# Four-layer graph network with edge messages, attention, normalisation and residual updates

A Trainium2 kernel in raw Bass, and a series of changes to it. Each change is traced through the code, then its result is given.

For each of four layers the kernel walks CH chunks of K = 13 edge tiles, in two buffers `b`, and then runs a stage over the nodes. SP loads row indices, edge features and marks; gpsimd gathers the indexed rows into `G` by K indirect DMAs per chunk; the tensor engine turns the membership matrices, forms products and sums messages into windows. The scalar engine copies PSUM results and applies activations, and the vector engine builds membership, messages, segment maxima and the window accumulators in `acc`. Semaphores order everything: DMA semaphores rise by 16 per transfer, and the chunk counters, which SP raises to 1 at the start, are awaited at `past(l, c)` or `gpast(l, c)`.

## The inputs

The reference program's inputs, by name, type and shape:

~~~text
x: float32 [6250, 128]
src: int32 [206250]
dst: int32 [206250]
edge_attr_64: float32 [206250, 64]
L0_gnn_W1: float32 [320, 128]
L0_gnn_b1: float32 [128]
L0_gnn_W2: float32 [128, 128]
L0_gnn_b2: float32 [128]
L0_gnn_U1: float32 [256, 128]
L0_gnn_c1: float32 [128]
L0_gnn_U2: float32 [128, 128]
L0_gnn_c2: float32 [128]
L0_gnn_gamma: float32 [128]
L0_gnn_beta: float32 [128]
L1_gnn_W: float32 [128, 128]
L1_gnn_att_src: float32 [4, 32]
L1_gnn_att_dst: float32 [4, 32]
L1_gnn_gat_bias: float32 [128]
L1_gnn_skip_W: float32 [128, 128]
L1_gnn_skip_b: float32 [128]
L1_gnn_ln_g: float32 [128]
L1_gnn_ln_b: float32 [128]
L2_gnn_W_src: float32 [128, 128]
L2_gnn_b_src: float32 [128]
L2_gnn_W_dst: float32 [128, 128]
L2_gnn_b_dst: float32 [128]
L2_gnn_W_val: float32 [128, 128]
L2_gnn_b_val: float32 [128]
L2_gnn_attn_l: float32 [4, 32]
L2_gnn_attn_r: float32 [4, 32]
L3_gnn_W: float32 [128, 128]
L3_gnn_att_src: float32 [8, 16]
L3_gnn_att_dst: float32 [8, 16]
L3_gnn_bias: float32 [128]
L3_gnn_gamma: float32 [128]
L3_gnn_beta: float32 [128]
~~~

## The kernel

This version passes the check below. Parts that the changes do not touch are left out, as marked.

~~~python
import concourse.bass as bass
from concourse import mybir
from contextlib import ExitStack
def gnn_program(nc, A, out):
    fp32 = mybir.dt.float32
    i32 = mybir.dt.int32
    ALU = mybir.AluOpType
    ACT = mybir.ActivationFunctionType
    AX = mybir.AxisListType
    P = 128
    N = out.shape[0]
    ED = A["edge_attr_64"].shape[0]
    K = A["src"].shape[2]
    CH = A["src"].shape[0]
    TILES = K * CH
    PAIRS = CH // 2
    GR = -(-K // 2)
    NP = A["x_cols"].shape[1]
    Q = 4
    BLK = Q * P
    NS = NP // BLK
    H, F = 8, 16
    FW = F + 1
    MW = H * FW
    SW = MW + H
    RW = SW + H
    JH = H * K
    S1 = K + 1
    NB = N // 64 + 1
    NBLK = -(-N // P)
    QN = [min(Q, NBLK - Q * s) for s in range(NS)]
    BATCH = [(0, 4), (4, 8), (8, 12), (12, K)]
    HALF = 8
    PARTED = [(0, 6), (6, 11), (11, K)]
    BIG = float(2 ** 100)
    SLOPE = 0.2
    EPS_LN = 1e-5
    PIECES = 4
    PIECE = TILES // PIECES
    JOIN = 2 * H * S1 + 2 * JH
    ctx = ExitStack()
    with ctx:
        def sb(name, shape, dt=fp32):
            return ctx.enter_context(nc.sbuf_tensor(name, shape, dt))
        counters = []
        def sem(name, counter=False):
            s = ctx.enter_context(nc.semaphore(name))
            if counter:
                counters.append(s)
            return s
        def chunk_sem(name):
            return sem(name, counter=True)
        def dram(name, shape, dt=fp32):
            return nc.dram_tensor(name, shape, dt, kind="Internal").ap()
        rows = [dram("rows0", (NP, P))] + [dram(f"rows{l}", (NBLK * P, SW)) for l in (1, 2, 3)]
        xrows = [A["x_rows"]] + [dram(f"xrows{l}", (NBLK * P, P)) for l in (1, 2)]
        marks_all = dram("marks_all", (TILES, 3 * P))
        flags = dram("flags", (NBLK, P))
        joins_all = dram("joins_all", (CH, JOIN))
        acc = sb("acc", [P, NB + 2, SW])
        xT = sb("xT", [P, NP])
        G = sb("G", [P, 2, K, SW])
        msg = sb("msg", [P, 2, K, SW])
        memb = sb("memb", [P, 2, K * P])
        membT = sb("membT", [P, K, P])
        rel = sb("rel", [P, TILES])
        jtab = sb("jtab", [1, CH * GR], i32)
        idx = sb("idx", [P, 2, K], i32)
        EF = HALF * P
        shared = sb("shared", [P, NB * P + 2 * EF])
        btab = shared[:, 0:NB * P].rearrange("p (j f) -> p j f", j=NB)
        ef = shared[:, NB * P:NB * P + 2 * EF].rearrange("p (b n) -> p b n", b=2)
        taken = [0]
        def part(n):
            o = taken[0]
            taken[0] += n
            return shared[:, o:o + n]
        adt = part((NB + 2) * H).rearrange("p (j h) -> p j h", h=H)
        adz = part(GR * (JH + K - 1)).rearrange("p (g c) -> p g c", g=GR)
        marks = part(2 * 3 * P).rearrange("p (b n) -> p b n", b=2)
        join = part(2 * JOIN).rearrange("p (b n) -> p b n", b=2)
# ... lines 82 to 92 left out
        counts = part(3 * NBLK).rearrange("p (m j) -> p m j", m=3)
        counts_t = part(P)
        some_at = taken[0]
        some_row = part(NBLK * P)
        s_agg = part(2 * BLK).rearrange("p (r n) -> p r n", r=2)
        s_hid = part(2 * BLK).rearrange("p (r n) -> p r n", r=2)
        assert taken[0] <= NB * P + 2 * EF
        taken[0] = some_at
        NH = NBLK * H
        zsum = part(NH)
        em = part(3 * NH).rearrange("p (m n) -> p m n", m=3)
        sel = part(2 * NH).rearrange("p (m n) -> p m n", m=2)
        own_rows = part(3 * Q * MW).rearrange("p (r q n) -> p r q n", r=3, q=Q)
        assert taken[0] <= NB * P + 2 * EF
        scratch = msg[:, :, :, :].rearrange("p b k n -> p (b k n)")
        gflat = G[:, :, :, :].rearrange("p b k n -> p (b k n)")
        mflat = memb[:, :, :].rearrange("p b n -> p (b n)")
        tflat = membT[:, :, :].rearrange("p k n -> p (k n)")
        def ring(flat, at, count, width=BLK):
            return flat[:, at:at + count * width].rearrange("p (r n) -> p r n", r=count)
        s_r, s_t = (ring(gflat, 2 * k * BLK, 2) for k in range(2))
        tab = ring(scratch, 0, 2, Q * RW).rearrange("p r (q n) -> p r q n", q=Q)
        s_new = ring(scratch, 2 * Q * RW, 3)
        s_x, s_base = ring(mflat, 0, 3), ring(mflat, 3 * BLK, 2)
        s_xb = ring(tflat, 0, 3)
        assert 2 * Q * RW + 3 * BLK <= 2 * K * SW and 5 * BLK <= 2 * K * P and 3 * BLK <= K * P
        def rowsof(a):
            return a.rearrange("p (q f) -> p q f", f=P)
        stats = sb("stats", [P, Q, 6])
        mv = sb("mv", [P, 2, 2, Q, 2])
        varn = sb("varn", [P, 2, 2, Q])
        rstd = sb("rstd", [P, 2, 2, Q])
        shift = sb("shift", [P, 2, 2, Q])
# ... lines 126 to 144 left out
        COL = {n: k for k, n in enumerate(
# ... lines 146 to 148 left out
        REP = ["L0_gnn_gamma", "L1_gnn_ln_g", "L0_gnn_c2", "L1_gnn_gat_bias", "L0_gnn_beta", "L1_gnn_ln_b"]
        cols = sb("cols", [P, len(COL)])
        def col(name):
            return cols[:, COL[name]:COL[name] + 1]
        acc_flat = acc[:, :, :].rearrange("p w n -> p (w n)")
        TE = K * P + 1
# ... lines 155 to 157 left out
        TO = 2 * TE + 3 * K * P
        t_dst = acc_flat[:, TO:TO + TILES].bitcast(i32)
        TJ = TO + TILES
        t_join = acc_flat[0:CH, TJ:TJ + JOIN]
        t_small = acc_flat[0:CH, TJ + JOIN:TJ + JOIN + 8 * S1].rearrange("p (m k) -> p m k", m=8)
        TW = TJ + JOIN + 8 * S1
        t_skip = acc_flat[:, TW:TW + P]
        SO = 4 * BLK
# ... lines 166 to 172 left out
        ps = ctx.enter_context(nc.psum_tensor("ps", [P, 8, BLK], fp32))
# ... lines 174 to 180 left out
        ps_wgt = ps[:, 7, 0:JH]
        ps_max = ps[:, 7, P:P + JH]
        ps_iota = ps[:, 7, 3 * P:4 * P]
        n_aggT, n_hidden, n_update, n_turned = (ps[:, k, :] for k in range(4))
        n_tab = [ps[:, 4 + k, 0:2 * RW] for k in range(2)]
        n_some = ps[0:NBLK, 4, 0:P]
        n_weighed, n_y_rows, f_relu_rows = ps[:, 0:2, :], ps[:, 6:8, :], ps[:, 4:6, :]
        loaded = sem("inputs_loaded")
        first_loaded = sem("first_inputs_loaded")
        x_loaded = [sem(f"features_loaded{k}") for k in range(4)]
        row0_stored = [sem(f"first_rows_stored{k}") for k in range(4)]
        gather_paced = sem("gather_paced")
        built = sem("constants_built")
        cleared = sem("weights_cleared")
        targets_in = sem("targets_loaded")
        step = sem("vector_setup_step")
        setup_pe = sem("setup_products_ready")
        setup_copied = sem("setup_products_copied")
        tables_in = sem("edge_tables_stored")
        row0_out, row0_ready = sem("first_rows_multiplied"), sem("first_rows_ready")
        btab_out, btab_ready = sem("target_halves_multiplied"), sem("target_halves_ready")
        acc_clear = sem("accumulators_cleared")
        iota_kept = sem("counts_kept")
        adz_clear = sem("padded_scores_cleared")
        gathered = [[sem(f"gathered_l{l}_{b}") for b in range(2)] for l in range(4)]
        idx_loaded = [sem(f"indices_loaded{b}") for b in range(2)]
        ef_loaded = [sem(f"edge_features_loaded{b}") for b in range(2)]
        marks_loaded = [sem(f"marks_loaded{b}") for b in range(2)]
        memb_ready = chunk_sem("membership_ready")
        turned = [chunk_sem(f"membership_turned{j}") for j in range(4)]
        turned_kept = [chunk_sem(f"membership_turned_kept{j}") for j in range(4)]
        messages = chunk_sem("messages_ready")
        summed = [chunk_sem(f"window_sums_of_part{p}_ready") for p in range(3)]
        added = [chunk_sem(f"window_sums_added{g}") for g in range(GR)]
        pre_ready = [chunk_sem(f"preactivation_ready{j}") for j in range(4)]
        pre_added = [chunk_sem(f"preactivation_added{j}") for j in range(4)]
        hidden = [chunk_sem(f"hidden_ready{j}") for j in range(4)]
# ... lines 218 to 252 left out
        CHUNK_ROWS = [slice(0, CH // 16 * 16), slice(CH // 16 * 16, CH)]
        N_LOADS = 16 + len(COL) + len(REP)
        N_BUILT = 10
        XP = [0, 1, 4, 8, NS]
        STEP_TABLES, STEP_ATT = 14, 15
        INNER, OUTER = 2 * NS, 3 * NS
        SLOTS = range(-3, NS + 4)
        PART = 4
        def at(t, late):
            return t - late if 0 <= t - late < NS else None
        def cols_of(s):
            return slice(s * BLK, s * BLK + QN[s] * P)
        def even(s, a, b):
            return acc[:, 8 * s + 1:8 * s + 2 * QN[s]:2, a:b]
        def odd_low(s, a, b):
            return acc[0:64, 8 * s:8 * s + 2 * QN[s] - 1:2, a:b]
        def odd_high(s, a, b):
            return acc[64:P, 8 * s + 2:8 * s + 2 * QN[s] + 1:2, a:b]
        PARTS = [(0, PART * Q), (PART * Q, NBLK)]
        def shares(m, s):
            return sel[:, m, s * Q * H:(s * Q + QN[s]) * H].rearrange("p (q h) -> p q h", h=H)
        def ring_uses(g, count):
            return g // count
        def past(l, c):
            return 2 + CH * l + c
        def gpast(l, c):
            return 2 + CH * (l - 1) + c
        @block.sync
        def _(sp):
            n_in = [0]
            def load(dst, src, s=loaded):
                sp.dma_start(dst, src).then_inc(s, 16)
                n_in[0] += s is loaded
# ... lines 286 to 292 left out
            def load_indices(l, c, b):
                sp.dma_start(idx[:, b, :], A["src"][bass.ds(c, 1), :, :]
                             .rearrange("o p k -> p (o k)")).then_inc(idx_loaded[b], 16)
            def load_edge_features(c, b):
                t0 = c * (K * P)
                sp.dma_start(ef[0:ED, b, :], A["edge_attr_64"][:, bass.ds(t0, EF)]).then_inc(ef_loaded[b], 16)
                sp.dma_start(ef[ED:2 * ED, b, 0:K * P - EF],
                             A["edge_attr_64"][:, bass.ds(t0 + EF, K * P - EF)]).then_inc(ef_loaded[b], 16)
            for b in range(2):
                load_indices(0, b, b)
            for counter in counters:
                sp.sem_inc(counter, 1)
            def store_first(s):
                sp.wait_ge(row0_ready, s + 1)
                sp.dma_start(rows[0][s * BLK:(s + 1) * BLK, :].rearrange("(q p) c -> p q c", p=P),
                             rowsof(scratch[:, (s % 4) * BLK:(s % 4 + 1) * BLK])).then_inc(row0_stored[s % 4], 16)
# ... lines 309 to 335 left out
                for d in CHUNK_ROWS:
                    sp.dma_start(marks_all.rearrange("(c k) (m n) -> m c k n", k=K, m=3)[m, d],
                                 t_marks[d, m, :].rearrange("c (k n) -> c k n", k=K)).then_inc(tables_in, 16)
            for d in CHUNK_ROWS:
                sp.dma_start(joins_all[d], t_join[d]).then_inc(tables_in, 16)
            def load_marks(l, c, b):
                sp.dma_start(marks[0:JH, b, :], marks_all[bass.ds(c * K, K), :].unsqueeze(0)
                             .to_broadcast([H, K, 3 * P])).then_inc(marks_loaded[b], 16)
                sp.dma_start(join[0:1, b, :], joins_all[bass.ds(c, 1), :]).then_inc(marks_loaded[b], 16)
            def edges(l, c, b, h, last=False):
                if last:
                    return
                sp.wait_ge(gathered[l][b], 16 * K * (h + 1))
                load_indices(l, c + 2, b)
                if l == 0:
                    sp.wait_ge(pre_ready[3], past(0, c))
                    load_edge_features(c + 2, b)
                else:
                    sp.wait_ge(max_ready, gpast(l, c))
                    sp.wait_ge(maxf_ready, gpast(l, c))
                    sp.wait_ge(carry_ready, gpast(l, c))
                    load_marks(l, c + 2, b)
            def load_rows(l, s):
                g = NS * l + s
                n, r = QN[s], g % 3
# ... lines 361 to 372 left out
            def store_features(l, s):
                g = NS * l + s
                n, r = QN[s], g % 3
                sp.wait_ge(n_xnew, g + 1)
                sp.dma_start(xrows[l + 1][s * BLK:s * BLK + n * P, :].rearrange("(q p) c -> p q c", p=P),
                             rowsof(s_new[:, r, 0:n * P])).then_inc(xnew_stored[r], 16)
            def store_table(l, s):
                g = NS * l + s
                n, r = QN[s], g % 2
                sp.wait_ge(n_tab_in, g + 1)
                sp.dma_start(rows[l + 1][s * BLK:s * BLK + n * P, :].rearrange("(q p) c -> p q c", p=P),
                             tab[:, r, 0:n, 0:SW]).then_inc(stored[r], 16)
            def node_stage(l):
# ... lines 386 to 388 left out
                else:
                    for r in range(3):
                        sp.wait_ge(xnew_stored[r], 16 * len(range(r, NS * l, 3)))
                if l == 1:
                    for r in range(2):
                        sp.wait_ge(stored[r], 16 * len(range(r, NS, 2)))
                for s in range(3):
                    load_rows(l, s)
# ... lines 397 to 414 left out
            for l in range(4):
                if l:
                    node_stage(l - 1)
                edges(l, 0, 0, 0)
                with sp.Fori(0, PAIRS - 2) as i:
                    edges(l, 2 * i + 1, 1, i)
                    edges(l, 2 * i + 2, 0, i + 1)
                edges(l, CH - 3, 1, PAIRS - 2)
            for s in range(NS):
                left = min(BLK, N - s * BLK)
# ... lines 425 to 432 left out
            for r in range(3):
                sp.wait_ge(xnew_stored[r], 16 * len(range(r, INNER + NS, 3)))
        @block.gpsimd
        def _(pool):
            nc.gpsimd.memset(ones[:, :], 1.0).then_inc(built, 1)
            nc.gpsimd.iota(iota[:, :], [[1, P]], base=0, channel_multiplier=0,
                           allow_small_or_imprecise_dtypes=True).then_inc(built, 1)
            nc.gpsimd.memset(wext[:, :, :], 0.0)
            nc.gpsimd.memset(t_bias, 0.0).then_inc(built, 1)
            pool.wait_ge(built, 3)
            nc.gpsimd.memset(t_bias[:, :, 0:MW].rearrange("p l (h f) -> p l h f", h=H)[:, :, :, F], 1.0).then_inc(built, 1)
            pool.wait_ge(built, 4)
            pool.sem_inc(cleared, 1)
            nc.gpsimd.affine_select(out=ident[:, :], in_=ones[:, :], compare_op=ALU.is_equal, fill=0.0, base=0,
                                    pattern=[[-1, P]], channel_multiplier=1).then_inc(built, 1)
            nc.gpsimd.affine_select(out=head8[:, :], in_=ones[:, 0:H], compare_op=ALU.is_ge, fill=0.0,
                                    base=0, pattern=[[-F, H]], channel_multiplier=1).then_inc(built, 1)
            pool.wait_ge(built, 6)
            nc.gpsimd.affine_select(out=head8[:, :], in_=head8[:, :], compare_op=ALU.is_ge, fill=0.0,
                                    base=F - 1, pattern=[[F, H]], channel_multiplier=-1).then_inc(built, 1)
            nc.gpsimd.affine_select(out=head4[:, :].rearrange("p (a b) -> p a b", b=2), in_=ones[:, 0:H]
                                    .rearrange("p (a b) -> p a b", b=2), compare_op=ALU.is_ge, fill=0.0,
                                    base=0, pattern=[[-2 * F, H // 2], [0, 2]], channel_multiplier=1).then_inc(built, 1)
            pool.wait_ge(built, 8)
            nc.gpsimd.affine_select(out=head4[:, :].rearrange("p (a b) -> p a b", b=2), in_=head4[:, :]
                                    .rearrange("p (a b) -> p a b", b=2), compare_op=ALU.is_ge, fill=0.0,
                                    base=2 * F - 1, pattern=[[2 * F, H // 2], [0, 2]],
                                    channel_multiplier=-1).then_inc(built, 1)
            nc.gpsimd.memset(minus_half[:, :], -0.5).then_inc(built, 1)
            def edges(l, c, b, h, early=False):
                pool.wait_ge(idx_loaded[b], 16 * (PAIRS * l + h + 1))
                if not early:
                    pool.wait_ge(messages, past(l, c - 2))
                pool.sem_inc(gather_paced, 1)
                for t in range(K):
                    nc.gpsimd.indirect_dma_start(
                        G[:, b, t, 0:rows[l].shape[1]], None, rows[l],
                        bass.IndirectOffsetOnAxis(idx[:, b, t:t + 1], 0)).then_inc(gathered[l][b], 16)
            def base_rows(l, s):
                g = NS * l + s
                n, x = QN[s], g % 3
                pool.wait_ge(x_in[x], 16 * (ring_uses(g, 3) + 1))
                if s >= 2:
                    pool.wait_ge(n_var[0], g - 1)
                if l == 0:
                    nc.gpsimd.tensor_tensor(rowsof(s_base[:, g % 2, 0:n * P]), rowsof(s_x[:, x, 0:n * P]),
                                            reps[:, 2, :].unsqueeze(1).to_broadcast([P, n, P]), ALU.add).then_inc(n_base, 1)
                else:
                    pool.wait_ge(own_in[x], 16 * (len([k for k in range(NS, g) if k % 3 == x]) + 1))
                    pool.wait_ge(n_sel, 1 if s < PART else 2)
                    nc.gpsimd.tensor_tensor(
                        s_base[:, g % 2, 0:n * P].rearrange("p (q h f) -> p q h f", q=n, h=H),
                        own_rows[:, x, 0:n, :].rearrange("p q (h f) -> p q h f", h=H)[:, :, :, 0:F],
                        shares(0, s).unsqueeze(3).to_broadcast([P, n, H, F]), ALU.mult).then_inc(n_base, 1)
            def residual_rows(l, s):
                g = NS * l + s
                n, x = QN[s], g % 3
                if s >= 2:
                    pool.wait_ge(n_agg, NS * l + min(s + 2, NS))
                if s >= 3:
                    pool.wait_ge(n_var[1], g - 2)
                nc.gpsimd.tensor_tensor(rowsof(s_xb[:, x, 0:n * P]), rowsof(s_x[:, x, 0:n * P]),
                                        reps[:, 4 + l, :].unsqueeze(1).to_broadcast([P, n, P]), ALU.add).then_inc(n_xb, 1)
            def power(k, l, s):
                g = NS * l + s
                pool.wait_ge(n_var[k], g + 1)
                if s >= 2:
                    pool.wait_ge((n_y, n_xnew)[k], g - 1)
                n = QN[s]
                nc.gpsimd.tensor_tensor(rstd[:, k, g % 2, 0:n], varn[:, k, g % 2, 0:n], minus_half[:, 0:n],
                                        ALU.pow).then_inc(n_rstd[k], 1)
            def node_stage(l):
# ... lines 505 to 517 left out
            for l in range(4):
                if l:
                    pool.wait_ge(summed[2], past(l - 1, CH - 1))
                    node_stage(l - 1)
                    for r in range(2):
                        pool.wait_ge(stored[r], 16 * len(range(r, NS * l, 2)))
                    for r in range(3):
                        pool.wait_ge(xnew_stored[r], 16 * len(range(r, NS * min(l, 2), 3)))
                else:
                    for k in range(4):
                        pool.wait_ge(row0_stored[k], 16 * len(range(k, NS, 4)))
                for b in range(2):
                    edges(l, b, b, 0, early=True)
                with pool.Fori(0, PAIRS - 1) as i:
                    for b in range(2):
                        edges(l, 2 * i + 2 + b, b, i + 1)
            pool.wait_ge(bn_var, 1)
            nc.gpsimd.tensor_tensor(bnsc[:, 0:1], bnsc[:, 0:1], minus_half[:, 0:1], ALU.pow).then_inc(bn_rstd, 1)
            for s in range(NS):
                n = QN[s]
                pool.wait_ge(n_var[0], INNER + s + 1)
                if s >= 2:
                    pool.wait_ge(n_xnew, OUTER + s - 1)
                nc.gpsimd.tensor_tensor(rstd[:, 0, s % 2, 0:n], varn[:, 0, s % 2, 0:n], minus_half[:, 0:n],
                                        ALU.pow).then_inc(n_rstd[0], 1)
        @block.tensor
        def _(pe):
# ... lines 545 to 600 left out
            def window_numbers(c):
                return nc.values_load_multi_w_load_instructions(
                    jtab[0:1, bass.ds(c * GR, GR)], engines=(pe.engine,), min_val=0, max_val=NB - 1,
                    skip_runtime_bounds_check_because="targets are node numbers")[1]
            def pre(c, b, j, win):
# ... lines 606 to 610 left out
                for k in range(*BATCH[j]):
                    o = ps_pre[j % 2][:, (k - BATCH[j][0]) * P:(k - BATCH[j][0] + 1) * P]
                    mm(o, membT[:, k, :], btab[:, bass.ds(win[k // 2], 1), :].rearrange("p o f -> p (o f)"),
                       start=True, stop=False)
                    h = k // HALF
                    last = mm(o, ef[:, b, (k - h * HALF) * P:(k - h * HALF + 1) * P], w1e[:, h, :], start=False, stop=True)
                last.then_inc(pre_ready[j], 1)
            def mlp(c, b, h, ahead=True):
                win = window_numbers(c)
                pe.wait_ge(ef_loaded[b], 32 * (h + 1))
                pre(c, b, 0, win)
                pre(c, b, 1, win)
                if ahead:
                    turn(0, c + 1, 1 - b, (0, 1))
                pre(c, b, 2, win)
                if ahead:
                    turn(0, c + 1, 1 - b, (2,))
                pre(c, b, 3, win)
                if ahead:
                    turn(0, c + 1, 1 - b, (3,))
                sums(0, c, b, P + 1, None)
            def target_scores(l, c, b, k0, k1):
# ... lines 633 to 637 left out
                for k in range(k0, k1):
                    last = mm(ps_sc[b][0:JH, :], adz[:, k // 2, K - 1 - k:K - 1 - k + JH], membT[:, k, :],
                              start=k == 0, stop=False)
                if k1 == K:
                    last.then_inc(dst_done, 1)
            def attention(l, c, b, ahead=True):
                pe.wait_ge(sc_kept, gpast(l, c))
                mm(ps_sc[b][0:JH, :], sflat[:, :], ident[:, :], start=False, stop=True).then_inc(sc_ready, 1)
                if ahead:
                    turn(l, c + 1, 1 - b, (0, 1))
                pe.wait_ge(seg_all, gpast(l, c))
                for w, e, s in ((0, P - 1, 1), (1, 0, 0)):
                    last = mm(ps_run[:, w * H * S1:(w + 1) * H * S1].rearrange("p (h k) -> p h k", h=H)[:, :, s:s + K],
                              segm[0:JH, e:e + 1], ident[0:JH, 0:JH].rearrange("p (h k) -> p h k", h=H),
                              start=True, stop=True)
                last.then_inc(ends_out, 1)
                if ahead:
                    turn(l, c + 1, 1 - b, (2, 3))
                pe.wait_ge(run_kept, gpast(l, c))
                pe.wait_ge(carry_ready, gpast(l, c))
                for w in range(2):
                    last = mm(ps_col[0:JH, w:w + 1], carry[0:1, w * JH:(w + 1) * JH], ones[0:1, 0:1],
                              start=True, stop=True)
                last.then_inc(carry_out, 1)
                if ahead:
                    pe.wait_ge(sc_copied, gpast(l, c))
                    target_scores(l, c + 1, 1 - b, 0, 8)
                if l == 1:
                    pe.wait_ge(maxf_ready, gpast(l, c))
                    nc.tensor.transpose(ps_max, maxf[0:JH, :], ident[0:JH, 0:JH]).then_inc(maxf_turned, 1)
                pe.wait_ge(wgt_ready, gpast(l, c))
                nc.tensor.transpose(ps_wgt, wgt[0:JH, :], ident[0:JH, 0:JH]).then_inc(wgt_turned, 1)
                if ahead:
                    target_scores(l, c + 1, 1 - b, 8, K)
                pe.wait_ge(fac_less, gpast(l, c))
                mm(ps_fac, memb[0:1, b, 0:P], factor[0:1, 2 * H:4 * H], start=True, stop=True).then_inc(fac_out, 1)
                pe.wait_ge(messages, past(l, c))
                if l == 1:
                    pe.wait_ge(maxf_kept, gpast(l, c))
                sums(l, c, b, SW if l == 1 else MW, None)
            def edges(l, c, b, h, ahead=True):
                if l == 0:
                    mlp(c, b, h, ahead)
                else:
                    attention(l, c, b, ahead)
# ... lines 683 to 754 left out
            for l in range(4):
# ... lines 756 to 765 left out
                edges(l, 0, 0, 0)
                with pe.Fori(0, PAIRS - 1) as i:
                    edges(l, 2 * i + 1, 1, i)
                    edges(l, 2 * i + 2, 0, i + 1)
                edges(l, CH - 1, 1, PAIRS - 1, ahead=False)
            for s in range(NS):
                pe.wait_ge(b_feat, s + 1)
# ... lines 773 to 787 left out
        def _(act):
            def copy(dst, src):
                return nc.scalar.activation(dst, src, ACT.Copy)
# ... lines 791 to 794 left out
            for k in range(NBLK // 4 + 1):
# ... lines 796 to 802 left out
                copy(btab[0:64, 2 * (j + first) - 1:2 * (j + m) - 2:2, :], src[0:64, first:m, :]).then_inc(btab_ready, 1)
            def keep_turned(l, c, j):
                act.wait_ge(turned[j], past(l, c))
                if l == 0:
                    act.wait_ge(pre_ready[j], past(l, c - 1))
                k0, k1 = BATCH[j]
                copy(membT[:, k0:k1, :], ps_mT[j % 2][:, 0:(k1 - k0) * P].rearrange("p (k n) -> p k n", k=k1 - k0)
                     ).then_inc(turned_kept[j], 1)
            def window_numbers(c):
                return nc.values_load_multi_w_load_instructions(
                    jtab[0:1, bass.ds(c * GR, GR)], engines=(act.engine,), min_val=0, max_val=NB - 1,
                    skip_runtime_bounds_check_because="targets are node numbers")[1]
            def pad_scores(l, c):
                win = window_numbers(c)
                act.wait_ge(dst_done, gpast(l, c - 1))
                for g in range(GR):
                    last = copy(adz[:, g, K - 1:K - 1 + JH].rearrange("p (h k) -> p h k", k=K)[:, :, 0],
                                adt[:, bass.ds(win[g] + 1, 1), :].rearrange("p o h -> p (o h)"))
                last.then_inc(adz_ready, 1)
            def relu(c, b, j):
                act.wait_ge(pre_added[j], past(0, c))
                m = msg[:, b, BATCH[j][0]:BATCH[j][1], 0:P]
                nc.scalar.activation(m, m, ACT.Relu).then_inc(hidden[j], 1)
            def mlp(c, b, ahead=True):
                for j in range(4):
                    relu(c, b, j)
                    if ahead and j == 1:
                        keep_turned(0, c + 1, 0)
                        keep_turned(0, c + 1, 1)
                    if ahead and j > 1:
                        keep_turned(0, c + 1, j)
            def attention(l, c, b, h, ahead=True):
                act.wait_ge(gathered[l][b], 16 * K * (h + 1))
                copy(sflat[:, :].rearrange("p (h k) -> p h k", h=H),
                     G[:, b, :, MW:SW].rearrange("p k h -> p h k")).then_inc(sc_kept, 1)
                if ahead:
                    pad_scores(l, c + 1)
                act.wait_ge(seg_fwd, gpast(l, c))
                copy(pair_sm[0:JH, 0:P], ps_sc[b][0:JH, :]).then_inc(sc_copied, 1)
                if ahead:
                    keep_turned(l, c + 1, 0)
                    keep_turned(l, c + 1, 1)
                act.wait_ge(fac_diff, gpast(l, c))
                nc.scalar.activation(factor[0:1, 2 * H:3 * H], factor[0:1, 2 * H:3 * H], ACT.Exp).then_inc(fac_exp, 1)
                if ahead:
                    keep_turned(l, c + 1, 2)
                if l == 1:
                    act.wait_ge(maxf_turned, gpast(l, c))
                    copy(msg[:, b, :, MW:SW].rearrange("p k h -> p h k"),
                         ps_max.rearrange("p (h k) -> p h k", h=H)).then_inc(maxf_kept, 1)
                act.wait_ge(diff_ready, gpast(l, c))
                nc.scalar.activation(wgt[0:JH, :], diff[0:JH, :], ACT.Exp).then_inc(wgt_ready, 1)
                if ahead:
                    keep_turned(l, c + 1, 3)
            def edges(l, c, b, h, ahead=True):
                if l == 0:
                    mlp(c, b, ahead)
                else:
                    attention(l, c, b, h, ahead)
            def normalise(dst, src, k, r, n, signal):
                for q in range(n):
                    f = slice(q * P, (q + 1) * P)
                    last = nc.scalar.activation(dst[:, f], src[:, f], ACT.Identity, bias=shift[:, k, r, q:q + 1],
                                                scale=rstd[:, k, r, q:q + 1])
                last.then_inc(signal, 1)
            def keep_means(s):
                act.wait_ge(n_aggT_out, s + 1)
                if s >= 2:
                    act.wait_ge(n_hid_out, s - 1)
                n = QN[s] * P
                copy(s_agg[:, s % 2, 0:n], n_aggT[:, 0:n]).then_inc(n_aggT_in, 1)
# ... lines 874 to 880 left out
            def inner(l, s):
                g = NS * l + s
                act.wait_ge(n_shift[0], g + 1)
                if s >= 2:
                    act.wait_ge(n_var[1], g - 1)
                normalise(n_y_rows[:, g % 2, :], s_r[:, g % 2, :], 0, g % 2, QN[s], n_y)
# ... lines 887 to 894 left out
            def keep_rows(l, s):
                g = NS * l + s
                act.wait_ge(n_newT, g + 1)
                copy(xT[:, cols_of(s)], n_turned[:, 0:QN[s] * P]).then_inc(n_kept, 1)
# ... lines 899 to 908 left out
            def own_weights(part):
                j0, j1 = PARTS[part]
                act.wait_ge(n_dm, part + 1)
                e = sel[:, :, j0 * H:j1 * H]
                nc.scalar.activation(e, e, ACT.Exp).then_inc(n_w, 1)
# ... lines 914 to 937 left out
                    s = at(t, 1)
                    if s is not None:
                        keep_rows(l, s)
            for l in range(4):
                if l:
                    act.wait_ge(added[GR - 1], past(l - 1, CH - 1))
                    node_stage(l - 1)
                    act.wait_ge(n_adt, NS * l)
                    act.wait_ge(adz_clear, l)
                if l:
                    pad_scores(l, 0)
                for j in range(4):
                    keep_turned(l, 0, j)
                edges(l, 0, 0, 0)
                with act.Fori(0, PAIRS - 1) as i:
                    edges(l, 2 * i + 1, 1, i)
                    edges(l, 2 * i + 2, 0, i + 1)
                edges(l, CH - 1, 1, PAIRS - 1, ahead=False)
            for s in range(NS):
                act.wait_ge(n_newT, OUTER + s + 1)
                n = QN[s] * P
                nc.scalar.activation(acc_flat[:, s * BLK:s * BLK + n], n_turned[:, 0:n], ACT.Identity,
                                     bias=col("L3_gnn_bias")).then_inc(b_in, 1)
            act.wait_ge(bn_ready, 1)
            def batch_normalise(s):
                if s >= 2:
                    act.wait_ge(f_res, s - 1)
                n = QN[s] * P
                nc.scalar.activation(f_relu_rows[:, s % 2, 0:n], acc_flat[:, s * BLK:s * BLK + n], ACT.Relu, bias=bnsc[:, 1:2],
                                     scale=bnsc[:, 0:1]).then_inc(f_relu, 1)
# ... lines 968 to 981 left out
        def _(dve):
# ... lines 983 to 985 left out
            def link(ins):
                done[0] += 1
                ins.then_inc(step, 1)
                dve.wait_ge(step, done[0])
# ... lines 990 to 1006 left out
            def make_membership(l, c, b):
                for p in range(3):
                    k0, k1 = PARTED[p]
                    n = k1 - k0
                    r = rel[:, bass.ds(c * K + k0, n)].unsqueeze(2).to_broadcast([P, n, P])
                    w = ps_iota.unsqueeze(1).to_broadcast([P, n, P])
                    dve.wait_ge(summed[p], past(l, c - 2))
# ... lines 1014 to 1021 left out
            def tables():
# ... lines 1023 to 1032 left out
                first, last = by_tile[:, :, 0], by_tile[:, :, P - 1]
                before = t_flt[:, 0:1]
                cont, single, both, back = (t_small[:, m, 0:K] for m in (2, 3, 4, 5))
                nxt = t_small[:, 6, 0:K]
                tt(cont[:, 0:1], first[:, 0:1], before, ALU.is_equal)
                nc.vector.memset(nxt, 0.0)
                tt(single, first, last, ALU.is_equal)
# ... lines 1040 to 1060 left out
            def window_numbers(c):
                return nc.values_load_multi_w_load_instructions(
                    jtab[0:1, bass.ds(c * GR, GR)], engines=(dve.engine,), min_val=0, max_val=NB - 1,
                    skip_runtime_bounds_check_because="targets are node numbers")[1]
            def keep_factor(l, c):
                dve.wait_ge(fac_out, gpast(l, c))
                ts(fspread[:, :], ps_fac, 1.0, None, ALU.add).then_inc(fac_spread, 1)
            def rescale(l, c, win):
                dve.wait_ge(fac_spread, gpast(l, c))
                two = acc[:, bass.ds(win[0], 2), :]
                dve.wait_ge(added[GR - 1], past(l, c - 1))
                if l == 1:
# ... lines 1073 to 1075 left out
            def add_sums(l, c, win, g0, g1):
                width = (P + 1, SW, MW, MW)[l]
                for g in range(g0, g1):
                    if g == 0 and l:
                        dve.wait_ge(fac_used, gpast(l, c))
                    else:
                        dve.wait_ge(added[g - 1], past(l, c) if g else past(l, c - 1))
                    a = acc[:, bass.ds(win[g] + 1, 1), 0:width].rearrange("p o n -> p (o n)")
                    tt(a, a, ps_sum[g][:, 0:width], ALU.add).then_inc(added[g], 1)
            def mlp(c, b, h, prev=True, ahead=True):
                if ahead:
                    make_membership(0, c + 1, 1 - b)
                if prev:
                    win = window_numbers(c - 1)
                    dve.wait_ge(summed[2], past(0, c - 1))
                    add_sums(0, c - 1, win, 0, GR)
                dve.wait_ge(gathered[0][b], 16 * K * (h + 1))
                for j in range(4):
                    k0, k1 = BATCH[j]
                    dve.wait_ge(pre_ready[j], past(0, c))
                    o = tt(msg[:, b, k0:k1, 0:P], G[:, b, k0:k1, 0:P],
                           ps_pre[j % 2][:, 0:(k1 - k0) * P].rearrange("p (k f) -> p k f", k=k1 - k0),
                           ALU.add)
                    o.then_inc(pre_added[j], 1)
                dve.wait_ge(pre_added[3], past(0, c))
                dve.sem_inc(messages, 1)
            def hk(a):
                return a.rearrange("p (h k) -> p h k", h=H)
            def attention(l, c, b, h, prev=True, ahead=True):
# ... lines 1105 to 1107 left out
                sm = segm[0:JH, :]
                dve.wait_ge(marks_loaded[b], 32 * (PAIRS * (l - 1) + h + 1))
                dve.wait_ge(sc_ready, gpast(l, c))
                scan(sm, brk, ps_sc[b][0:JH, :], -BIG, ALU.add, ALU.max).then_inc(seg_fwd, 1)
# ... lines 1112 to 1121 left out
                HS = H * S1
# ... lines 1123 to 1158 left out
                else:
                    dve.sem_inc(maxf_ready, 1)
                dve.wait_ge(sc_copied, gpast(l, c))
                both = pair_sm[0:JH, :]
# ... lines 1163 to 1174 left out
            def edges(l, c, b, h, prev=True, ahead=True):
                if l == 0:
                    mlp(c, b, h, prev, ahead)
                else:
                    attention(l, c, b, h, prev, ahead)
# ... lines 1180 to 1190 left out
            def then(ins):
                count[0] += 1
                ins.then_inc(nvec, 1)
                dve.wait_ge(nvec, count[0])
# ... lines 1195 to 1202 left out
            def shifts(k, r, n, ready, value, signal):
                dve.wait_ge(ready, value)
                stt(shift[:, k, r, 0:n], mv[:, k, r, 0:n, 0], -1.0, rstd[:, k, r, 0:n], ALU.mult,
                    ALU.mult).then_inc(signal, 1)
            def of_heads(a, n=F):
                return a.rearrange("p q (h f) -> p q h f", h=H)[:, :, :, 0:n]
            def all_sums(dst, a, j0, j1, step=1):
                def cols_at(p0, p1, i):
                    v = acc[p0:p1, 2 * j0 + i:2 * j1 + i - 1:2, :]
                    return v[:, :, a] if step == 1 else v[:, :, 0:MW].rearrange("p j (h f) -> p j h f", h=H)[:, :, :, a]
                tt(dst[0:64], cols_at(0, 64, 1), cols_at(0, 64, 0), ALU.add)
                then(tt(dst[64:P], cols_at(64, P, 1), cols_at(64, P, 2), ALU.add))
            def both_halves(s, a, b):
                e = even(s, a, b)
                tt(e[0:64], e[0:64], odd_low(s, a, b), ALU.add)
                then(tt(e[64:P], e[64:P], odd_high(s, a, b), ALU.add))
                return e
            def by_head(a):
                return a.rearrange("p (j h) -> p j h", h=H)
# ... lines 1222 to 1263 left out
            def weighed(e, w, dst=None):
                n = w.shape[1]
                f = of_heads(e)
                return tt(f if dst is None else dst, f, w.unsqueeze(3).to_broadcast([P, n, H, F]), ALU.mult)
            def wide(a, n):
                return a.rearrange("p (q h f) -> p q h f", q=n, h=H)
            def weights_of(s):
                return zsum[:, s * Q * H:(s * Q + QN[s]) * H].rearrange("p (q h) -> p q h", h=H)
            def means(s):
                e = both_halves(s, 0, P)
                inv = counts[:, 1, s * Q:s * Q + QN[s]].unsqueeze(2).to_broadcast([P, QN[s], P])
                tt(e, e, inv, ALU.mult).then_inc(n_agg, 1)
            def shared_sums(s):
                g = NS + s
                weighed(both_halves(s, 0, MW), shares(1, s), wide(n_weighed[:, g % 2, 0:QN[s] * P], QN[s])).then_inc(n_agg, 1)
# ... lines 1279 to 1309 left out
            def value_sums(s):
                g = NS * 2 + s
                weighed(both_halves(s, 0, MW), weights_of(s), wide(n_weighed[:, g % 2, 0:QN[s] * P], QN[s])).then_inc(n_agg, 1)
# ... lines 1313 to 1370 left out
            for l in range(4):
# ... lines 1372 to 1377 left out
                if l == 0:
# ... lines 1379 to 1383 left out
                    for k in range(4):
                        dve.wait_ge(row0_stored[k], 16 * len(range(k, NS, 4)))
                    link(nc.vector.memset(msg[:, :, :, P:P + 1], 1.0))
                    dve.wait_ge(built, N_BUILT)
# ... lines 1388 to 1398 left out
                if l:
                    edges(l, 0, 0, 0, prev=False)
                with dve.Fori(0, PAIRS - 1) as i:
                    edges(l, 2 * i + 1, 1, i)
                    edges(l, 2 * i + 2, 0, i + 1)
                edges(l, CH - 1, 1, PAIRS - 1, ahead=False)
                finish_edges(l)
            inverse_weights(1e-16, 1e-30, 0)
# ... lines 1407 to 1442 left out
def _lay(a, pad, value):
    import numpy as np
    return np.pad(a, [(0, pad)] + [(0, 0)] * (a.ndim - 1), constant_values=value)
def kernel(**inputs):
# ... lines 1447 to 1449 left out
    P, K = 128, 13
# ... lines 1451 to 1471 left out
    rows = dst.reshape(chunks, K * P)
    before = np.concatenate([np.full((1, 1), -1, rows.dtype), rows[:-1, -1:]])
    arrays["dst_rows"] = np.ascontiguousarray(np.concatenate([before, rows], axis=1))
    arrays["edge_attr_64"] = np.ascontiguousarray(_lay(a["edge_attr_64"], pad, 0).T)
    nc = bacc.Bacc("TRN2", target_bir_lowering=False, num_devices=1, dynamic_dma_scratch_size=8192)
    aps, fed = {}, {}
    for name, v in arrays.items():
        aps[name] = nc.dram_tensor(f"in_{name}", v.shape, mybir.dt.from_np(v.dtype), kind="ExternalInput").ap()
        fed[f"in_{name}"] = v
    out = nc.dram_tensor("out", (n, P), mybir.dt.float32, kind="ExternalOutput").ap()
# ... lines 1482 to 1485 left out
~~~

## The check

Each version is built for the chip and then run in the instruction-level simulator with its race detector on. The run must end, and the outputs must be finite and agree with the reference within bounds. A version can fail by a data race (a PSUM bank conflict among them), a semaphore race, a deadlock, NaN or inf, wrong values, a read of memory that it has not written, or a refusal by the build. The simulator fills memory that was never written with NaN and refuses most reads of bytes that still belong to an earlier tile.

## Change 1, to the kernel above

~~~diff
--- before.py
+++ after.py
@@ -66,6 +66,7 @@
         rel = sb("rel", [P, TILES])
         jtab = sb("jtab", [1, CH * GR], i32)
         idx = sb("idx", [P, 2, K], i32)
+        spacer = sb("spacer", [1, 256])
         EF = HALF * P
         shared = sb("shared", [P, NB * P + 2 * EF])
         btab = shared[:, 0:NB * P].rearrange("p (j f) -> p j f", j=NB)
@@ -190,6 +191,7 @@
         x_loaded = [sem(f"features_loaded{k}") for k in range(4)]
         row0_stored = [sem(f"first_rows_stored{k}") for k in range(4)]
         gather_paced = sem("gather_paced")
+        spaced = sem("gather_spaced")
         built = sem("constants_built")
         cleared = sem("weights_cleared")
         targets_in = sem("targets_loaded")
@@ -202,7 +204,7 @@
         acc_clear = sem("accumulators_cleared")
         iota_kept = sem("counts_kept")
         adz_clear = sem("padded_scores_cleared")
-        gathered = [[sem(f"gathered_l{l}_{b}") for b in range(2)] for l in range(4)]
+        gathered = [[sem(f"rows_gathered{m}_{b}") for b in range(2)] for m in range(2)]
         idx_loaded = [sem(f"indices_loaded{b}") for b in range(2)]
         ef_loaded = [sem(f"edge_features_loaded{b}") for b in range(2)]
         marks_loaded = [sem(f"marks_loaded{b}") for b in range(2)]
@@ -345,7 +347,7 @@
             def edges(l, c, b, h, last=False):
                 if last:
                     return
-                sp.wait_ge(gathered[l][b], 16 * K * (h + 1))
+                sp.wait_ge(gathered[l // 2][b], 16 * K * (PAIRS * (l % 2) + h + 1))
                 load_indices(l, c + 2, b)
                 if l == 0:
                     sp.wait_ge(pre_ready[3], past(0, c))
@@ -465,9 +467,13 @@
                     pool.wait_ge(messages, past(l, c - 2))
                 pool.sem_inc(gather_paced, 1)
                 for t in range(K):
+                    if t:
+                        nc.gpsimd.memset(spacer[:, :], 0.0).then_inc(spaced, 1)
+                        pool.wait_ge(spaced, (K - 1) * (CH * l + c) + t)
+                        pool.sem_inc(gather_paced, 1)
                     nc.gpsimd.indirect_dma_start(
                         G[:, b, t, 0:rows[l].shape[1]], None, rows[l],
-                        bass.IndirectOffsetOnAxis(idx[:, b, t:t + 1], 0)).then_inc(gathered[l][b], 16)
+                        bass.IndirectOffsetOnAxis(idx[:, b, t:t + 1], 0)).then_inc(gathered[l // 2][b], 16)
             def base_rows(l, s):
                 g = NS * l + s
                 n, x = QN[s], g % 3
@@ -832,7 +838,7 @@
                     if ahead and j > 1:
                         keep_turned(0, c + 1, j)
             def attention(l, c, b, h, ahead=True):
-                act.wait_ge(gathered[l][b], 16 * K * (h + 1))
+                act.wait_ge(gathered[l // 2][b], 16 * K * (PAIRS * (l % 2) + h + 1))
                 copy(sflat[:, :].rearrange("p (h k) -> p h k", h=H),
                      G[:, b, :, MW:SW].rearrange("p k h -> p h k")).then_inc(sc_kept, 1)
                 if ahead:
~~~

The change puts a semaphore-tracked memset of a new `spacer` between consecutive row gathers of a chunk, and lets two layers share each pair of `gathered` semaphores. Two things are to be checked: whether every wait on `gathered`, the one in the vector engine's `mlp` included, stands for all K gathers of its chunk, and whether each `spaced` target equals the memsets issued by then.

Pool issues K = 13 gathers per chunk, each adding 16 to `gathered[l // 2][b]`, and serves PAIRS chunks per layer and buffer. Chunk `h` therefore starts from 16 * K * (PAIRS * (l % 2) + h) and ends 16 * K higher, which is what the SP and ACT waits ask for. The line `dve.wait_ge(gathered[0][b], 16 * K * (h + 1))` runs in `mlp`, for l = 0 only, where `l // 2` and `l % 2` are both 0. Later gathers cannot supply a missing share: within a layer they follow `idx_loaded[b]`, whose load SP starts after its own wait on `gathered`, and a new layer's follow `pool.wait_ge(summed[2], past(l - 1, CH - 1))`.

`spaced` comes from `sem`, not `chunk_sem`, so it starts at 0. A chunk holds memsets for t = 1 to 12, and CH * l + c chunks precede it. At `t`, (K - 1) * (CH * l + c) + t memsets have been issued, exactly the target. Each write of `spacer` thus follows the completion of the one before it.

Verdict: it passes the check.

Result: the version passed the check.

## Change 2, to the kernel above

~~~diff
--- before.py
+++ after.py
@@ -31,6 +31,7 @@
     QN = [min(Q, NBLK - Q * s) for s in range(NS)]
     BATCH = [(0, 4), (4, 8), (8, 12), (12, K)]
     HALF = 8
+    IN_FLIGHT = 2
     PARTED = [(0, 6), (6, 11), (11, K)]
     BIG = float(2 ** 100)
     SLOPE = 0.2
@@ -465,6 +466,8 @@
                     pool.wait_ge(messages, past(l, c - 2))
                 pool.sem_inc(gather_paced, 1)
                 for t in range(K):
+                    if t >= IN_FLIGHT:
+                        pool.wait_ge(gathered[l][b], 16 * (K * h + t + 1 - IN_FLIGHT))
                     nc.gpsimd.indirect_dma_start(
                         G[:, b, t, 0:rows[l].shape[1]], None, rows[l],
                         bass.IndirectOffsetOnAxis(idx[:, b, t:t + 1], 0)).then_inc(gathered[l][b], 16)
~~~

The change makes the gpsimd engine, from the third row gather of a chunk on, wait on `gathered[l][b]` before it issues the next one. Two things are to be checked: whether an intermediate value of `gathered[l][b]` identifies the gathers that have landed while another is in flight, and whether `K * h` counts the earlier gathers on that semaphore.

In the first chunk on buffer 0, gathers t = 0 and t = 1 are issued with no wait between them, and each adds 16 to `gathered[0][0]`. At t = 2 the new line asks for 16 * (K * 0 + 2 + 1 - 2) = 16 while both may be outstanding. The Trainium skill's DMA page says that each of 16 engines posts its own +1 as it finishes, and that two DMAs in flight on one semaphore fill each other's count. The value 16 can be all of gather 0, all of gather 1, or a share of each, so it identifies neither.

`K * h` is right: the semaphore belongs to one layer and one buffer, and `h` chunks of K gathers precede. But every such wait asks for one gather fewer than have been issued.

On a chip the data would survive, since each gather fills its own `G[:, b, t, ...]` and the readers await 16 * K * (h + 1). The rule broken is that one definite set of increments must meet a wait, and the first paced gather breaks it.

Verdict: it fails with a semaphore race.

Result: the version failed with a semaphore race.

~~~text
SemaphoreRace: Pool (I-822) waits for semaphore $125 gathered_l0_0 >= 16, which can be met by Pool (I-816) (incremented it to 16) and also by Pool (I-819) (incremented it to 32): on hardware the wait may pass after either.
~~~

## Change 3, to the kernel above

~~~diff
--- before.py
+++ after.py
@@ -190,6 +190,7 @@
         x_loaded = [sem(f"features_loaded{k}") for k in range(4)]
         row0_stored = [sem(f"first_rows_stored{k}") for k in range(4)]
         gather_paced = sem("gather_paced")
+        indices_paced = sem("indices_paced")
         built = sem("constants_built")
         cleared = sem("weights_cleared")
         targets_in = sem("targets_loaded")
@@ -202,7 +203,9 @@
         acc_clear = sem("accumulators_cleared")
         iota_kept = sem("counts_kept")
         adz_clear = sem("padded_scores_cleared")
-        gathered = [[sem(f"gathered_l{l}_{b}") for b in range(2)] for l in range(4)]
+        IN_FLIGHT = 3
+        TURNS = [len(range(r, K, IN_FLIGHT)) for r in range(IN_FLIGHT)]
+        gathered = [[sem(f"rows_gathered{b}_{r}") for r in range(IN_FLIGHT)] for b in range(2)]
         idx_loaded = [sem(f"indices_loaded{b}") for b in range(2)]
         ef_loaded = [sem(f"edge_features_loaded{b}") for b in range(2)]
         marks_loaded = [sem(f"marks_loaded{b}") for b in range(2)]
@@ -345,7 +348,10 @@
             def edges(l, c, b, h, last=False):
                 if last:
                     return
-                sp.wait_ge(gathered[l][b], 16 * K * (h + 1))
+                for r in range(IN_FLIGHT):
+                    if r:
+                        sp.sem_inc(indices_paced, 1)
+                    sp.wait_ge(gathered[b][r], 16 * TURNS[r] * (PAIRS * l + h + 1))
                 load_indices(l, c + 2, b)
                 if l == 0:
                     sp.wait_ge(pre_ready[3], past(0, c))
@@ -465,9 +471,13 @@
                     pool.wait_ge(messages, past(l, c - 2))
                 pool.sem_inc(gather_paced, 1)
                 for t in range(K):
+                    r, before = t % IN_FLIGHT, t // IN_FLIGHT
+                    if before:
+                        pool.wait_ge(gathered[b][r], 16 * (TURNS[r] * (PAIRS * l + h) + before))
+                        pool.sem_inc(gather_paced, 1)
                     nc.gpsimd.indirect_dma_start(
                         G[:, b, t, 0:rows[l].shape[1]], None, rows[l],
-                        bass.IndirectOffsetOnAxis(idx[:, b, t:t + 1], 0)).then_inc(gathered[l][b], 16)
+                        bass.IndirectOffsetOnAxis(idx[:, b, t:t + 1], 0)).then_inc(gathered[b][r], 16)
             def base_rows(l, s):
                 g = NS * l + s
                 n, x = QN[s], g % 3
@@ -832,7 +842,8 @@
                     if ahead and j > 1:
                         keep_turned(0, c + 1, j)
             def attention(l, c, b, h, ahead=True):
-                act.wait_ge(gathered[l][b], 16 * K * (h + 1))
+                for r in range(IN_FLIGHT):
+                    act.wait_ge(gathered[b][r], 16 * TURNS[r] * (PAIRS * l + h + 1))
                 copy(sflat[:, :].rearrange("p (h k) -> p h k", h=H),
                      G[:, b, :, MW:SW].rearrange("p k h -> p h k")).then_inc(sc_kept, 1)
                 if ahead:
@@ -1089,7 +1100,8 @@
                     win = window_numbers(c - 1)
                     dve.wait_ge(summed[2], past(0, c - 1))
                     add_sums(0, c - 1, win, 0, GR)
-                dve.wait_ge(gathered[0][b], 16 * K * (h + 1))
+                for r in range(IN_FLIGHT):
+                    dve.wait_ge(gathered[b][r], 16 * TURNS[r] * (h + 1))
                 for j in range(4):
                     k0, k1 = BATCH[j]
                     dve.wait_ge(pre_ready[j], past(0, c))
~~~

The change spreads a chunk's row gathers over three semaphores per buffer, kept across layers, and has each gather of a chunk from the fourth on wait for the one three before it. Two things are to be checked: whether each `gathered[b][r]` has at most one gather outstanding when its count is awaited, and whether the waits in `edges`, `attention` and `mlp` together cover all K gathers of the chunk.

K = 13 gives `TURNS` = [5, 4, 4]. From t = 3 on, Pool waits for 16 * (TURNS[r] * (PAIRS * l + h) + before) before it issues. PAIRS * l + h earlier chunks used buffer `b`, and `before` = t // 3 gathers of this chunk went to `r`, so the target counts every gather yet issued on that semaphore. The first three have no such wait, but within a layer they follow `idx_loaded[b]`, whose load SP starts after waiting on all three semaphores; a new layer's follow `pool.wait_ge(summed[2], past(l - 1, CH - 1))`. Each semaphore has one gather in flight, so the mixing of counts that the Trainium skill's DMA page describes cannot occur.

SP and ACT loop over r = 0, 1, 2 and ask for 16 * TURNS[r] * (PAIRS * l + h + 1), which adds 5 + 4 + 4 = 13 gathers for the chunk. `mlp` runs for l = 0 only, so its 16 * TURNS[r] * (h + 1) is the same number. All three waits precede the reads of `G[:, b, k0:k1, 0:P]`, and all 13 tiles are covered.

Verdict: it passes the check.

Result: the version passed the check.
